# A change to a kernel

A Trainium2 kernel in raw Bass. Each change is traced through the code before it is run; then its result is given, and at the end why.

## The inputs

From the reference program:

~~~python
kernel_name = 'mk_seq_postln_d1_jaxref_r8_03d467'
~~~

The reference program's inputs, by name, type and shape:

~~~text
L0_attn_x: float32 [1, 2048, 128]
L0_attn_W_in: float32 [784, 128]
L0_attn_dt_W: float32 [16, 16]
L0_attn_dt_b: float32 [16]
L0_attn_A_log: float32 [16]
L0_attn_D_param: float32 [16]
L0_attn_W_out: float32 [128, 128]
L0_attn_norm_w: float32 [128]
L0_ffn_keys: float32 [16, 128]
L0_ffn_w1: float32 [16, 512, 128]
L0_ffn_b1: float32 [16, 512]
L0_ffn_w2: float32 [16, 128, 512]
L0_ffn_b2: float32 [16, 128]
L0_ffn_rw: float32 [16, 128]
L0_ffn_rb: float32 [16]
~~~

## The kernel

This version passes the check below. Parts that the changes do not touch are left out, as marked.

~~~python
from contextlib import ExitStack
import numpy as np
import concourse.bass as bass
from concourse import mybir
ALU = mybir.AluOpType
ACT = mybir.ActivationFunctionType
AX_X = mybir.AxisListType.X
F32 = mybir.dt.float32
BF16 = mybir.dt.bfloat16
I32 = mybir.dt.int32
U32 = mybir.dt.uint32
P = 128
D = 128
S = 2048
NT = S // P
H, HD, NS = 16, 8, 16
Q = 64
NC = P // Q
HH = H // 2
HQ = H // 4
# ... lines 21 to 28 stand in the diff
ROW = D + 3 * TOPK
RA, RI, RG = D, D + TOPK, D + 2 * TOPK
SKIP = float(4 * S * TOPK)
EPS_LN, EPS_RMS = 1e-5, 1e-6
class Step:
    def __init__(self, base, unroll, off, peeled):
        self.base, self.unroll, self.off, self.peeled = base, unroll, off, peeled
    def back(self, k):
        return Step(self.base, self.unroll, self.off - k, self.peeled)
    def val(self, mul=1, add=0):
        fixed = self.off * mul + add
        return fixed if self.peeled else self.base * (self.unroll * mul) + fixed
    def count(self):
        return self.val(1, 1)
    def slot(self, ring):
        return self.off % ring
# ... lines 45 to 50 stand in the diff
        return not self.peeled or self.off >= k
def run_steps(eng, body, n, unroll, lo, last, top=None):
    hi = lo + (n - lo) // unroll * unroll
    for s in range(lo):
        if top and s % unroll == 0:
            top(Step(0, unroll, s, True))
        body(Step(0, unroll, s, True))
    with eng.Fori(lo // unroll, hi // unroll) as i:
        if top:
            top(Step(i, unroll, 0, False))
        for u in range(unroll):
            body(Step(i, unroll, u, False))
    for s in range(hi, last):
        if top and s % unroll == 0:
            top(Step(0, unroll, s, True))
        body(Step(0, unroll, s, True))
# ... lines 67 to 71 left out
def const_table():
    p = np.arange(P)[:, None]
    cols = {}
    cols["ident"] = np.eye(P)
    same = (p // Q) == (np.arange(P)[None] // Q)
    cols["decay"] = same * ((p <= np.arange(P)[None]) * 1.0 - 0.5)
    cols["chunk0"] = np.repeat((p < Q) * 1.0, P, 1)
    cols["chunk1"] = np.repeat((p >= Q) * 1.0, P, 1)
    cols["before"] = (p < np.arange(P)[None]) * 1.0
    cols["ones"] = np.ones((P, P))
    cols["causal"] = (p % Q <= np.arange(Q)[None]) * 1.0
    cols["head4"] = (p % Q // NS == np.arange(HQ)[None]) * 1.0
    cols["head16"] = (p // NS == np.arange(H)[None] % HH) * 1.0
    cols["eids"] = np.tile(np.arange(E), (P, TOPK)) * 1.0
# ... lines 86 to 93 stand in the diff
        at[k] = (n, n + v.shape[1])
        n += v.shape[1]
        out.append(v.astype(np.float32))
    return at, np.ascontiguousarray(np.concatenate(out, 1))
SMALL = {"dt_b": (0, 16), "A_log": (16, 32), "D_param": (32, 48), "rb": (48, 64), "norm_w": (64, 65)}
def block_and_moe(nc, d, debug=None):
    at, _ = const_table()
    with ExitStack() as ctx:
        def sb(name, shape, dt=F32):
            return ctx.enter_context(nc.sbuf_tensor(name, shape, dt))
# ... lines 104 to 110 left out
        xT_all = sb("xT_all", [D, S])
# ... lines 112 to 115 left out
        kT = sb("kT", [D, 2, E])
        kw = sb("kw", [D, E])
        ksq = sb("ksq", [D, E])
        kb = sb("kb", [P, E])
        w1s = sb("w1s", [D, E, WB])
        w2s = sb("w2s", [P, E, FB, D])
# ... lines 122 to 124 left out
        def view(*shape):
            n = int(np.prod(shape))
            a = shared[:, used[0]:used[0] + n]
            used[0] += n
            if len(shape) > 1:
                names = " ".join("abcd"[:len(shape)])
                a = a.rearrange(f"p ({names}) -> p {names}", **dict(zip("abcd", shape)))
            return a
# ... lines 133 to 135 left out
        dtu, dta, dte, dtl, dts, dA = (view(NT * H) for n in range(6))
# ... lines 137 to 140 left out
        ts, gs, gx = view(NT, NC, H), view(NT * NC, H), view(NT * NC, H)
        gm = sb("gm", [P, NT * NC, H])
        before = sb("before", [P, P], BF16)
# ... lines 144 to 150 left out
        cb = [view(4, P), view(4, P)]
        cbd = [view(2, NC, HQ * Q) for i in range(2)]
        sc = [view(H, Q) for i in range(2)]
# ... lines 154 to 160 left out
        rows = two("rows", [P, ROW])
# ... lines 162 to 165 left out
        lg = two("lg", [P, E])
        v8, i8 = two("v8", [P, 8]), two("i8", [P, 8], U32)
        nv, gsum, gr = two("nv", [P, 1]), two("gsum", [P, 1]), two("gr", [P, 1])
        ge = two("ge", [P, TOPK])
        oh = two("oh", [P, TOPK, E])
        ohs = two("ohs", [P, TOPK, E])
# ... lines 172 to 181 stand in the diff
        tb = sb("tb", [P, 4, NBP])
        tbi = sb("tbi", [P, 2, NBP], I32)
        rowat = sb("rowat", [P, NBP])
        rp, g1, g2, pen = (sb(n, [P, NBP]) for n in ("rp", "g1", "g2", "pen"))
        warm = sb("warm", [P, 1])
        RB = 4
        used[0] = 0
# ... lines 189 to 194 stand in the diff
        idi = [sb(f"idi{i}", [P, 1], I32) for i in range(RB)]
        yb = [view(D), view(D)]
        yw = [view(D) for i in range(RB)]
        w1f, w2f = w1s[:].rearrange("p e f -> p (e f)"), w2s[:].rearrange("p e f d -> p (e f d)")
        def group_view(a, base, g, width):
            n = GT * width
            return a[:, base + g * n:base + (g + 1) * n].rearrange("p (t w) -> p t w", t=GT)
        y4 = [group_view(w1f, 0, g, TOPK * D) for g in range(NG)]
# ... lines 203 to 205 left out
        bank = [ctx.enter_context(nc.psum_tensor(f"bank{i}", [P, 512], F32)) for i in range(8)]
        xrows = nc.dram_tensor("xrows", (E * S, ROW), F32, kind="Internal").ap()
        yrows = nc.dram_tensor("yrows", (S * TOPK, D), F32, kind="Internal").ap()
        def c(name):
            return cst[:, at[name][0]:at[name][1]]
# ... lines 211 to 214 left out
        ld = {k: sem("ld_" + k) for k in "cst small dtlow xT0 xT1 xT2 xT3 win wout k x w1 w2 b2".split()}
# ... lines 216 to 225 left out
        sent = [sems(f"sent{k}", 2) for k in range(TOPK)]
        cnt_mm, c2, tb_mm, tab_done = (sem(n) for n in "cnt_mm c2 tb_mm tab_done".split())
        names3 = "bt_mm h_mm yb_mm bt_act w1_dve ht_act yb_dve yw_act c_id id_dve gt_dve"
        s3 = {n: sem(n) for n in names3.split()}
        got = sems("got", RB)
        put = sems("put", RB)
        names4 = "sum_fin c_fin sh_fin bn_fin ag_fin ve_fin pow_fin o_fin"
        sf = {n: sem(n) for n in names4.split()}
        y4in, oout = sems("y4in", NG), sem("oout")
        block = ctx.enter_context(nc.Block())
# ... lines 236 to 243 stand in the diff
        def _(sp):
            def load(k, dst, src):
                sp.dma_start(dst, src).then_inc(ld[k], 16)
            load("dtlow", dtlow[:], d["dtlow"])
            for g in range(4):
                load(f"xT{g}", xT_all[:, g * 4 * P:(g + 1) * 4 * P], d["xT"][:, g * 4 * P:(g + 1) * 4 * P])
            for k, dst in (("small", small), ("win", winT), ("cst", cst), ("k", kT), ("wout", woutT), ("x", x_all)):
                load(k, dst[:], d[{"win": "winT", "k": "kT", "wout": "woutT", "cst": "consts"}.get(k, k)])
            sp.wait_ge(zero_set, 1)
            sp.dma_start(xrows.rearrange("(e r) w -> r e w", e=E)[0:P, :, :],
                         zrow[:].unsqueeze(1).broadcast_to([P, E, ROW])).then_inc(zero_out, 16)
            sp.dma_start(w1s[:, :, 0:F + FB], d["w1T"]).then_inc(ld["w1"], 16)
            sp.dma_start(w1s[:, :, F + FB:WB], d["b2"].partition_broadcast(P).rearrange("p (e f) -> p e f", e=E)
                         ).then_inc(ld["b2"], 16)
            sp.dma_start(w2s[:], d["w2T"]).then_inc(ld["w2"], 16)
            sp.wait_ge(tab_done, 1)
            for k in range(TOPK):
                for j in range(2):
                    sp.wait_ge(sent[k][j], 16 * (NT // 2))
            def rows_in(s):
                b = s
                if not b.live(NBLK):
                    return
# ... lines 267 to 275 stand in the diff
                sp.dma_start(y4[g], yrows.rearrange("(g t p k) d -> g p t (k d)", g=NG, t=GT, k=TOPK)[g]
                             ).then_inc(y4in[g], 16)
        @block.tensor
        def _(pe):
            mm = pe.matmul
            pe.wait_ge(ld["dtlow"], 16)
            mm(bank[5][:, 0:H], dtlow[:, 0:D], dtlow[:, D:D + H], start=True, stop=True).then_inc(wc_mm, 1)
            pe.wait_ge(wc_cp, 1)
            for t in range(NT):
                if t % 4 == 0:
                    pe.wait_ge(ld[f"xT{t // 4}"], 16)
                m = mm(bank[6][:, t * H:(t + 1) * H], xT_all[:, t * P:(t + 1) * P], wdt[:, :], start=True, stop=True)
            m.then_inc(dtp_mm, 1)
            pe.wait_ge(wxd_done, 1)
            for t in range(NT):
                m = mm(bank[XD_BANKS[t // 4]][:, t % 4 * D:(t % 4 + 1) * D], xT_all[:, t * P:(t + 1) * P], wxd[:, :],
# ... lines 292 to 295 left out
            pe.wait_ge(ld["cst"], 16)
            mm(bank[7][:, 0:E], c("ones"), ksq[:, :], start=True, stop=True).then_inc(ksq_mm, 1)
            pe.wait_ge(s0v, 5)
            mm(bank[3][:, 0:NT * H], c("decay"), dA[:, :], start=True, stop=True)
            mm(bank[4][:, 0:256], c("chunk0"), dA[:, :], start=True, stop=True)
            mm(bank[4][:, 256:512], c("chunk1"), dA[:, :], start=True, stop=True).then_inc(dec_mm, 1)
            pe.wait_ge(xd_cp, 4)
            pe.wait_ge(kb_done, 1)
            for t in range(NT):
                m = mm(bank[Z_BANKS[t // 4]][:, t % 4 * D:(t % 4 + 1) * D], xT_all[:, t * P:(t + 1) * P],
# ... lines 306 to 308 left out
            def bank_of_z(t, n):
                if t.peeled and t.off == 0:
                    pe.wait_ge(sil_act, n)
            def project_cb(t):
                if t.had(1):
                    pe.wait_ge(s1["bd_act"], t.back(1).count())
                for k, c0 in enumerate((384, 512, 128, 256)):
                    m = mm(bank[2][:, k * P:(k + 1) * P], winT[:, c0:c0 + P], xT_all[:, bass.ds(t.val(P), P)],
# ... lines 317 to 324 left out
            def y_cross(t):
                b = t.slot(2)
                bank_of_z(t, 3)
                pe.wait_ge(s1["h_dve"], t.val(NC, 1))
# ... lines 329 to 331 left out
                for j in range(2):
                    for q in range(NC):
                        m = mm(bank[5][q * Q:(q + 1) * Q, j * 64:(j + 1) * 64], cb[b][:, j, q * Q:(q + 1) * Q],
                               hs[b][:, q, j, :], start=(j == 0), stop=False, skip_group_check=True)
                m.then_inc(s1["yc_mm"], 1)
            def y_intra(t, quarter):
                b = t.slot(2)
                for i in range(quarter * 4, quarter * 4 + 4):
# ... lines 340 to 342 left out
                    for q in range(NC):
                        r = slice(q * Q, (q + 1) * Q)
                        m = mm(bank[5][r, h * HD:(h + 1) * HD], sc[b][r, h, :], xz[b][r, q, h * HD:(h + 1) * HD],
                               start=False, stop=(i == H - 1), skip_group_check=True)
                if quarter == 3:
                    m.then_inc(s1["y_mm"], 1)
            def project(t):
# ... lines 350 to 354 left out
                mm(bank[b][:, 0:384], xT[b][:, :], winT[:, 0:384], start=True, stop=True).then_inc(s1["pj_mm"], 1)
            def tail_read(s):
                for done, t, mul, add in ((s1["res_dve"], s.back(4), 1, 1), (s1["lg_dve"], s.back(5), 1, 1),
                                          (s1["c_rb"], s.back(6), 5, 2)):
                    if t.live(NT):
                        pe.wait_ge(done, t.val(mul, add))
            def states(t):
# ... lines 362 to 365 left out
                if t.had(1):
                    pe.wait_ge(s1["c_st"], t.val(NC))
                for j in range(2):
                    m = mm(bank[7][:, j * P:(j + 1) * P], bs[b][:, j * P:(j + 1) * P],
                           xz[b][:, :, j * 64:(j + 1) * 64], start=True, stop=True)
                m.then_inc(s1["st_mm"], 1)
            def tail_free(s):
                if s.back(1).live(NT):
                    pe.wait_ge(s1["c_st"], s.back(1).val(NC, NC))
                else:
                    tail_read(s)
            def out_product(t):
                tail_free(t.back(-3))
                pe.wait_ge(s1["yt_act"], t.count())
                mm(bank[7][:, 256:384], yT[t.slot(2)][:, :], woutn[:, :], start=True, stop=True).then_inc(s1["wo_mm"], 1)
            def scores(t, j):
# ... lines 382 to 384 left out
                for q in range(NC):
                    for r in range(2):
                        half = slice(r * Q, (r + 1) * Q)
                        m = mm(bank[3 + r][q * Q:(q + 1) * Q, j * 256:(j + 1) * 256], cb[b][half, 2 + j, q * Q:(q + 1) * Q],
                               cbd[b][half, j, q, :], start=True, stop=True, skip_group_check=True)
# ... lines 390 to 398 left out
            def router(t):
                if t.peeled and not t.back(-1).live(NT):
                    tail_free(t.back(-4))
                pe.wait_ge(s1["x2t_act"], t.count())
                mm(bank[7][:, 384:384 + E], x2T[t.slot(2)][:, :], kw[:, :], start=True, stop=True).then_inc(s1["lg_mm"], 1)
            def positions(t):
                b = t.slot(2)
                if t.peeled and not t.back(-1).live(NT):
                    tail_free(t.back(-5))
                pe.wait_ge(s1["oh_dve"], t.count())
                if t.had(1):
                    pe.wait_ge(s1["c_rb"], t.back(1).val(5, 2))
                mm(bank[7][:, 400:400 + E], before[:, :], msk[b][:, :], start=True, stop=False)
                mm(bank[7][:, 400:400 + E], ones16[:, :], acc[b][:, :], start=False, stop=True).then_inc(s1["pos_mm"], 1)
# ... lines 413 to 415 left out
                         (lambda t: y_intra(t, 2), 2), (lambda t: scores(t, 1), 1), (x2_transpose, 4),
                         (lambda t: y_intra(t, 3), 2), (out_product, 3), (router, 4), (positions, 5))
                for fn, lag in order:
                    if s.back(lag).live(NT):
                        fn(s.back(lag))
            pe.wait_ge(ld["win"], 16)
            run_steps(pe, step, NT, 2, LO1, N1)
            pe.wait_ge(s1["c_rb"], (NT - 1) * 5 + 1)
            mm(bank[0][:, 0:E], ones16[:, :], acc[NT % 2][:, :], start=True, stop=True).then_inc(cnt_mm, 1)
            pe.wait_ge(c2, 18)
# ... lines 426 to 432 stand in the diff
            def hidden(b):
                u, w = b.slot(2), w1c[b.slot(RB)]
                pe.wait_ge(s3["bt_act"], b.count())
# ... lines 436 to 446 stand in the diff
                    pe.wait_ge(s3["yb_dve"], b.back(2).count())
                for f in range(FB):
                    m = mm(bank[5 + u][:, 0:D], hT[u][:, f * P:(f + 1) * P], w2s[:, bass.ds(ex, 1), f, :],
                           start=(f == 0), stop=(f == FB - 1))
                m.then_inc(s3["yb_mm"], 1)
            def step3(s):
                for fn, lag in ((rows_transpose, -1), (hidden, 0), (expert_out, 1)):
                    if s.back(lag).live(NBLK):
                        fn(s.back(lag))
            pe.wait_ge(tab_done, 1)
# ... lines 457 to 463 stand in the diff
            for g in range(NG):
                mm(bank[g][:, 0:GT * D].rearrange("p (t d) -> p t d", t=GT), ident,
                   x2_all[:, g * GT:(g + 1) * GT, :], start=True, stop=False)
            for g in range(NG):
                pe.wait_ge(y4in[g], 16)
                for k in (2, 3):
                    mm(bank[g][:, 0:GT * D].rearrange("p (t d) -> p t d", t=GT), ident,
                       y4[g][:, :, k * D:(k + 1) * D], start=False, stop=False)
                pe.wait_ge(sf["c_fin"], g + 1)
                mm(bank[g][:, 0:GT * D].rearrange("p (t d) -> p t d", t=GT), ident, s4[g],
                   start=False, stop=True).then_inc(sf["sum_fin"], 1)
        @block.vector
        def _(ve):
            tt, ts_, stt = ve.tensor_tensor, ve.tensor_scalar, ve.scalar_tensor_tensor
            ve.memset(zrow[:], 0.0).then_inc(zero_set, 1)
            for i in range(2):
# ... lines 480 to 485 stand in the diff
            ve.wait_ge(ld["small"], 16)
            ve.wait_ge(ld["win"], 16)
            tt(wxd[:].rearrange("p (h w) -> p h w", h=H), winT[:, 0:D].rearrange("p (h w) -> p h w", h=H),
               sm("D_param").unsqueeze(2).broadcast_to([P, H, HD]), ALU.mult).then_inc(wxd_done, 1)
            ve.wait_ge(ld["k"], 16)
            tt(ksq[:], kT[:, 0, :], kT[:, 0, :], ALU.mult).then_inc(ksq_done, 1)
            stt(out=kw[:], in0=kT[:, 0, :], scalar=2.0, in1=kT[:, 1, :], op0=ALU.mult, op1=ALU.add)
            ve.wait_ge(ld["cst"], 16)
            ve.tensor_copy(before[:], c("before"))
            ve.tensor_copy(ones16[:], c("ones")).then_inc(bf_done, 1)
            ve.wait_ge(ld["small"], 16)
# ... lines 497 to 499 left out
            def over_tiles(a):
                return a.unsqueeze(1).broadcast_to([P, NT, H])
            tt(v3(dtu), bank[6][:, 0:NT * H].rearrange("p (t h) -> p t h", t=NT), over_tiles(sm("dt_b")),
               ALU.add).then_inc(s0v, 1)
            ve.wait_ge(s0v, 1)
            stt(out=dta[:], in0=dtu[:], scalar=-1.0, in1=dtu[:], op0=ALU.mult, op1=ALU.min).then_inc(s0v, 1)
# ... lines 506 to 512 left out
            tt(kb[:], sm("rb"), bank[7][:, 0:E], ALU.subtract).then_inc(kb_done, 1)
            ve.wait_ge(ld["wout"], 16)
            ts_(woutn[:], woutT[:], sm("norm_w"), None, ALU.mult).then_inc(wo_done0, 1)
            ve.wait_ge(s0a, 3)
            stt(out=dts[:], in0=dtu[:], scalar=0.0, in1=dtl[:], op0=ALU.max, op1=ALU.add).then_inc(s0v, 1)
            ve.wait_ge(s0v, 3)
            stt(out=v3(dA), in0=v3(dts), scalar=-1.0, in1=over_tiles(expA[:]), op0=ALU.mult,
                op1=ALU.mult).then_inc(s0v, 2)
# ... lines 521 to 528 left out
            tt(gs[:, 0:NT * NC - 1, :], tsq[:, 0:NT * NC - 1, :], tsq[:, 1:NT * NC, :], ALU.add).then_inc(s0v, 1)
            ve.wait_ge(s0a, 5)
            tt(fB[:].rearrange("p t h -> p (t h)"), dts[:], fE[:], ALU.mult)
            ve.wait_ge(s0a, 6)
            tt(gm[:], gx[:], c("head16").unsqueeze(1).broadcast_to([P, NT * NC, H]), ALU.mult).then_inc(gm_done, 1)
            ve.wait_ge(gm_done, 1)
            def y_scale(t):
# ... lines 536 to 540 left out
                tt(by_head(yr[b][:]), by_head(bank[5][:, 0:D]), factor(fC, t), ALU.mult).then_inc(s1["y_sc"], 1)
            def y_add(t):
                b = t.slot(2)
                ve.wait_ge(s1["y_sc"], t.count())
                tt(yr[b][:], yr[b][:], of_tile(xd_all, t), ALU.add).then_inc(s1["y_add"], 1)
            def of_tile(a, t):
                return a[:, bass.ds(t.val(), 1), :].rearrange("p o d -> p (o d)")
            def by_head(a):
                return a.rearrange("p (h w) -> p h w", h=H)
            def factor(f, t, r=slice(0, P)):
                return f[r, bass.ds(t.val(), 1), :].rearrange("p o h -> p (o h)").unsqueeze(2).broadcast_to(
                    [r.stop - r.start, H, HD])
            def take_x(t):
# ... lines 554 to 557 left out
                for q in range(NC):
                    r = slice(q * Q, (q + 1) * Q)
                    m = tt(by_head(xz[b][r, q, :]), by_head(bank[b][r, 0:D]), factor(fB, t, r), ALU.mult)
# ... lines 561 to 563 left out
            def carry_sum(t, q):
# ... lines 565 to 568 left out
                if q == 1 or t.had(1):
                    ve.wait_ge(s1["h_dve"], t.val(NC, q))
                tt(st[q][:], hs[b][:, q, :, :], sv[:, :, q, :], ALU.add).then_inc(s1["c_st"], 1)
            def carry_scale(t, q):
# ... lines 573 to 576 left out
                ve.wait_ge(s1["c_st"], t.val(NC, q + 1))
                g = gm[:, bass.ds(t.val(NC, q), 1), :].rearrange("p o h -> p (o h)").unsqueeze(2)
                tt(states_after(t, q).rearrange("p j (h w) -> p (j h) w", h=HH),
                   st[q][:].rearrange("p j (h w) -> p (j h) w", h=HH),
                   g.broadcast_to([P, H, HD]), ALU.mult).then_inc(s1["h_dve"], 1)
            def residual(t):
# ... lines 583 to 589 left out
                tt(res[b][:], bank[7][:, 256:384], x_all[:, bass.ds(t.val(), 1), :].rearrange("p o d -> p (o d)"),
                   ALU.add).then_inc(s1["res_dve"], 1)
# ... lines 592 to 594 left out
            def res_moments(t):
                wait_apart(ve, [(s1["c_ln"], t.val(2, 1))], clr, 1)
                ve.bn_aggr(mv[t.slot(2)][:], bn[t.slot(2)][:]).then_inc(s1["c_ln"], 1)
            def res_var(t):
                ve.wait_ge(s1["c_ln"], t.val(2, 2))
                if t.had(2):
                    ve.wait_ge(s1["pow2"], t.back(2).count())
                ts_(vre[t.slot(2)][:], mv[t.slot(2)][:, 1:2], EPS_LN, None, ALU.add).then_inc(s1["ve_dve"], 1)
            def causal(t, j):
# ... lines 604 to 608 left out
                tt(heads, bank[3 + j][:, :].rearrange("p (j h i) -> p j h i", j=2, h=HQ),
                   c("causal").unsqueeze(1).unsqueeze(1).broadcast_to([P, 2, HQ, Q]), ALU.mult).then_inc(s1[f"sm{j}_dve"], 1)
            def mean_square(t):
# ... lines 612 to 615 left out
                ts_(ms[b][:], ss[b][:], 1.0 / D, EPS_RMS, ALU.mult, ALU.add).then_inc(s1["ms_dve"], 1)
            def gated(t):
# ... lines 618 to 623 left out
                stt(out=yg[b][:], in0=yr[b][:], scalar=rs[b][:, 0:1], in1=of_tile(sil_all, t), op0=ALU.mult,
                    op1=ALU.mult).then_inc(s1["yg_dve"], 1)
            def normed(t):
# ... lines 627 to 632 left out
                ts_(x2[b][:], res[b][:], mv[b][:, 0:1], rv[b][:, 0:1], ALU.subtract,
                    ALU.mult).then_inc(s1["x2_dve"], 1)
            def logits(t):
# ... lines 636 to 641 left out
                stt(out=lg[b][:], in0=bank[7][:, 384:384 + E], scalar=xsq[b][:, 0:1], in1=kb[:], op0=ALU.subtract,
                    op1=ALU.add).then_inc(s1["lg_dve"], 1)
# ... lines 644 to 648 left out
            def best_ids(t):
                b = t.slot(2)
                wait_apart(ve, [(s1["c_ra"], t.val(3, 1))], clr, 1)
                ve.max_index(i8[b][:], v8[b][:], lg[b][:]).then_inc(s1["c_ra"], 1)
                ts_(nv[b][:], v8[b][:, 0:1], -1.0, None, ALU.mult).then_inc(s1["gate_dve"], 1)
            def one_hot(t):
                b = t.slot(2)
                ve.wait_ge(s1["c_ra"], t.val(3, 2))
                tt(oh[b][:], c("eids").rearrange("p (k e) -> p k e", k=TOPK),
                   i8[b][:, 0:TOPK].unsqueeze(2).broadcast_to([P, TOPK, E]), ALU.is_equal).then_inc(s1["c_ra"], 1)
            def chosen(t):
                b = t.slot(2)
                ve.wait_ge(s1["c_ra"], t.val(3, 3))
                if t.had(2):
                    ve.wait_ge(s1["pos_mm"], t.back(2).count())
                with nc.allow_low_precision("0/1 values"):
                    ve.tensor_reduce(msk[b][:], oh[b][:].rearrange("p k e -> p e k"), AX_X, ALU.add).then_inc(s1["oh_dve"], 1)
            def pack_row(t):
                b = t.slot(2)
                if t.had(2):
                    for k in range(TOPK):
                        ve.wait_ge(sent[k][b], t.back(2).dma(2))
                ve.wait_ge(s1["oh_dve"], t.count())
                ve.tensor_copy(rows[b][:, RA:RI], i8[b][:, 0:TOPK])
                ve.tensor_copy(rows[b][:, RI:RG], c("tokid").rearrange("p (t k) -> p t k", t=NT)
                               [:, bass.ds(t.val(), 1), :].rearrange("p o k -> p (o k)"))
            def place(t):
                b = t.slot(2)
                ve.wait_ge(s1["pos_mm"], t.count())
                if t.had(1):
                    ve.wait_ge(s1["c_rb"], t.val(5))
                tt(acc[1 - b][:], acc[b][:], msk[b][:], ALU.add).then_inc(s1["c_rb"], 1)
                tt(pos[b][:], bank[7][:, 400:400 + E], c("ebase"), ALU.add).then_inc(s1["c_rb"], 1)
            def place_of_chosen(t):
                b = t.slot(2)
                ve.wait_ge(s1["c_rb"], t.val(5, 2))
                tt(ohs[b][:], oh[b][:], pos[b][:].unsqueeze(1).broadcast_to([P, TOPK, E]), ALU.mult).then_inc(s1["c_rb"], 1)
# ... lines 686 to 688 left out
            def slots(t):
                ve.wait_ge(s1["c_rb"], t.val(5, 3))
                ve.tensor_reduce(slf[t.slot(2)][:], ohs[t.slot(2)][:], AX_X, ALU.add).then_inc(s1["c_rb"], 1)
            def gates(t):
                b = t.slot(2)
                ve.wait_ge(s1["c_gate"], t.count())
                ts_(rows[b][:, RG:ROW], ge[b][:], gr[b][:, 0:1], None, ALU.mult).then_inc(s1["c_rb"], 1)
            def slots_out(t):
                ve.wait_ge(s1["c_rb"], t.val(5, 4))
                ve.tensor_copy(sli[t.slot(2)][:], slf[t.slot(2)][:]).then_inc(s1["slot_dve"], 1)
            def step(s):
                for fn, lag in ((residual, 4), (logits, 5), (place, 6), (res_stats, 4), (best, 5),
# ... lines 701 to 708 left out
                        fn(s.back(lag))
            ve.wait_ge(ld["x"], 16)
            ve.wait_ge(s0a, 6)
            run_steps(ve, step, NT, 2, LO1, N1)
            links = [0]
            def link(ins):
# ... lines 715 to 760 stand in the diff
                ve.wait_ge(s3["c_id"], b.count())
                if b.had(RB):
                    ve.wait_ge(s3["id_dve"], b.back(RB).count())
                    ve.wait_ge(s3["yw_act"], b.back(RB).count())
                ve.tensor_reduce(idg[r][:], sel8[u][:], AX_X, ALU.add).then_inc(s3["gt_dve"], 1)
            def row_ids(b):
                r = b.slot(RB)
# ... lines 768 to 779 stand in the diff
                u = b.slot(2)
# ... lines 781 to 786 stand in the diff
                    if s.back(lag).live(NBLK):
                        fn(s.back(lag))
# ... lines 789 to 795 stand in the diff
            def stats(g):
                ve.wait_ge(sf["sum_fin"], g + 1)
                for t in range(GT):
                    m = ve.bn_stats(bn4[:, g * GT + t, :], bank[g][:, t * D:(t + 1) * D])
                m.then_inc(sf["bn_fin"], 1)
            def moments(g):
# ... lines 802 to 805 left out
            def variances(g):
                r = slice(g * GT, (g + 1) * GT)
                ve.wait_ge(sf["ag_fin"], g + 1)
                ts_(ve4[:, r], mv4[:, r, 1:2].rearrange("p t o -> p (t o)"), EPS_LN, None, ALU.add).then_inc(sf["ve_fin"], 1)
            def shifts(g):
                r = slice(g * GT, (g + 1) * GT)
                ve.wait_ge(sf["pow_fin"], g + 1)
                stt(out=sh4[:, r], in0=mv4[:, r, 0:1].rearrange("p t o -> p (t o)"), scalar=-1.0, in1=rv4[:, r],
                    op0=ALU.mult, op1=ALU.mult).then_inc(sf["sh_fin"], 1)
# ... lines 815 to 819 left out
        def _(ac):
            act, cp = ac.activation, ACT.Copy
            def x_copy(t):
                if t.had(2):
                    ac.wait_ge(s1["pj_mm"], t.back(2).count())
                act(xT[t.slot(2)][:], xT_all[:, bass.ds(t.val(P), P)], cp).then_inc(s1["xt_act"], 1)
            ac.wait_ge(ld["xT0"], 16)
            x_copy(Step(0, 2, 0, True))
            x_copy(Step(0, 2, 1, True))
            ac.wait_ge(ld["small"], 16)
# ... lines 830 to 833 left out
            ac.wait_ge(ld["cst"], 16)
            act(dtl[:], dte[:], ACT.Ln, bias=c("ones")[:, 0:1]).then_inc(s0a, 1)
# ... lines 836 to 844 left out
            def x2_keep(t):
                ac.wait_ge(s1["x2_dve"], t.count())
                act(x2_all[:, bass.ds(t.val(), 1), :].rearrange("p o d -> p (o d)"), x2[t.slot(2)][:],
                    cp).then_inc(s1["x2k_act"], 1)
            def cb_copy(t):
# ... lines 850 to 852 left out
                if t.peeled and t.off == 0:
# ... lines 854 to 881 left out
            def row_copy(t):
                b = t.slot(2)
                ac.wait_ge(s1["x2k_act"], t.count())
                if t.had(2):
                    for k in range(TOPK):
                        ac.wait_ge(sent[k][b], t.back(2).dma(2))
                act(rows[b][:, 0:D], x2_all[:, bass.ds(t.val(), 1), :].rearrange("p o d -> p (o d)"),
# ... lines 889 to 897 left out
            def gate_exp(t):
                b = t.slot(2)
                ac.wait_ge(s1["gate_dve"], t.count())
                if t.had(2):
                    ac.wait_ge(s1["c_rb"], t.back(2).val(5, 5))
                act(ge[b][:], v8[b][:, 0:TOPK], ACT.Exp, bias=nv[b][:, 0:1], accum_out=gsum[b][:, 0:1]).then_inc(s1["ge_act"], 1)
# ... lines 904 to 908 left out
            run_steps(ac, step, NT - 2, 2, LO1, N1)
            act(warm[:], c("ones")[:, 0:1], ACT.Gelu)
            def bt_copy(b):
                ac.wait_ge(s3["bt_mm"], b.count())
                if b.had(2):
                    ac.wait_ge(s3["h_mm"], b.back(2).count())
                act(xbT[b.slot(2)][:], bank[0][:, 0:P], cp).then_inc(s3["bt_act"], 1)
            def gelu(b):
                u, w = b.slot(2), w1c[b.slot(RB)]
# ... lines 918 to 923 stand in the diff
                m.then_inc(s3["ht_act"], 1)
            def weigh(b):
                u, r = b.slot(2), b.slot(RB)
                ac.wait_ge(s3["yb_dve"], b.count())
                ac.wait_ge(s3["gt_dve"], b.count())
                if b.had(RB):
                    ac.wait_ge(put[r], b.back(RB).dma(RB))
                act(yw[r][:], yb[u][:], cp, scale=idg[r][:, 1:2]).then_inc(s3["yw_act"], 1)
            def step3(s):
                for fn, lag in ((bt_copy, -1), (gelu, 0), (weigh, 2)):
# ... lines 934 to 940 stand in the diff
                    at_t = g * GT + t
                    m = act(o4[g][:, t, :], bank[g][:, t * D:(t + 1) * D], ACT.Identity, scale=rv4[:, at_t:at_t + 1],
                            bias=sh4[:, at_t:at_t + 1])
                m.then_inc(sf["o_fin"], 1)
                ac.wait_ge(sf["o_fin"], g + 1)
                ac.dma_start(d["out"].rearrange("(g t p) d -> g p t d", g=NG, t=GT)[g], o4[g]).then_inc(oout, 16)
            ac.wait_ge(oout, 16 * NG)
        @block.gpsimd
        def _(po):
            po.wait_ge(ld["cst"], 16)
            mhalf = c("mhalf")[:, 0:1]
            def power(src, dst, ready, done, t):
                po.wait_ge(ready, t.count())
                po.tensor_tensor(dst[t.slot(2)][:], src[t.slot(2)][:], mhalf, ALU.pow).then_inc(done, 1)
            def pow_rms(t):
                if t.had(2):
                    po.wait_ge(s1["yg_dve"], t.back(2).count())
                power(ms, rs, s1["ms_dve"], s1["pow1"], t)
            def pow_ln(t):
                if t.had(2):
                    po.wait_ge(s1["x2_dve"], t.back(2).count())
                power(vre, rv, s1["ve_dve"], s1["pow2"], t)
            def send(t):
                b = t.slot(2)
                wait_apart(po, [(s1["slot_dve"], t.count()), (s1["row_act"], t.count())], zero_out, 16)
                for k in range(TOPK):
                    po.indirect_dma_start(out=xrows, out_offset=bass.IndirectOffsetOnAxis(ap=sli[b][:, k:k + 1], axis=0),
                                          in_=rows[b][:, :], in_offset=None).then_inc(sent[k][b], 16)
# ... lines 969 to 971 left out
                        fn(s.back(lag))
            po.wait_ge(zero_out, 16)
            run_steps(po, step, NT, 2, LO1, N1)
            def give(b):
                r = b.slot(RB)
                wait_apart(po, [(s3["yw_act"], b.count()), (s3["id_dve"], b.count())], zero_out, 16)
# ... lines 978 to 984 stand in the diff
                po.tensor_tensor(rv4[:, r], ve4[:, r], c("mhalf"), ALU.pow).then_inc(sf["pow_fin"], 1)
_OUT = ((1, 2048, 128), "float32")
def kernel(**inputs):
    import numpy as _np
    import concourse.bacc as _bacc
    from concourse import mybir as _mybir
# ... lines 991 to 994 left out
    def rep(v):
        return _np.broadcast_to(v[None, :], (P, v.shape[0]))
    def flat(v):
        return _np.ascontiguousarray(v)
    host = {
# ... lines 1000 to 1008 left out
        "w1T": flat(_np.concatenate([a["L0_ffn_w1"].transpose(2, 0, 1),
                                     a["L0_ffn_b1"].reshape(E, FB, P).transpose(2, 0, 1)], 2)),
        "w2T": flat(a["L0_ffn_w2"].transpose(2, 0, 1).reshape(FB, P, E, D).transpose(1, 2, 0, 3)),
# ... lines 1012 to 1015 left out
    d["out"] = nc.dram_tensor("out_0", (S, D), F32, kind="ExternalOutput").ap()
# ... lines 1017 to 1019 left out
~~~

## The check

Each version is built for the chip and then run in the instruction-level simulator with its race detector on. The run must end, and the outputs must be finite and agree with the reference within bounds. A version can fail by a data race, a semaphore race, a deadlock, NaN or inf, wrong values, a read of memory that it has not written, or a refusal by the build. The simulator fills memory that was never written with NaN and refuses most reads of bytes that still belong to an earlier tile. The race detector takes semaphore waits and drains, with what follows from them, as order. Queue order serves between TensorE's matmuls and transposes, except in the row-tile case below; on another engine it does not order a compute instruction's write after an earlier compute instruction's read, whatever the distance. It also counts as data races, when nothing orders them, two engines on one PSUM bank and 32-partition quadrant, reads included; two matmuls from different row tiles of one tiling mode into one bank and quadrant; and two Pool instructions in which different Q7 cores both read or both write the same 16 partitions, the cores being counted from each operand's start partition. A wait on an engine's compute instruction covers its earlier compute instructions. Most reads of SBUF or PSUM bytes last written under another tensor's name are refused, padding included.

## Change 1, to the kernel above

~~~diff
--- before.py
+++ after.py
@@ -21,8 +21,10 @@
 E, TOPK, F = 16, 4, 512
 HEADS = (0, 1, 2, 3, 8, 9, 10, 11, 4, 5, 6, 7, 12, 13, 14, 15)
 FB = F // P
-NBLK = S * TOPK // P + E - 1
-NBP = NBLK + 1
+NF, NM = S * TOPK // P, E // 2
+NBLK = NF + NM
+NBP = NF + 2 * NM
+HB = P // 2
 WB = F + FB + D
 GT = 2
 NG = NT // GT
@@ -45,6 +47,14 @@
     def dma(self, ring):
         turn = self.off // ring
         return 16 * (turn + 1) if self.peeled else self.base * (16 * (self.unroll // ring)) + 16 * (turn + 1)
+    def mixed(self):
+        return self.peeled and self.off >= NF
+    def entry(self, h):
+        return NF + 2 * (self.off - NF) + h
+    def rows_got(self, ring):
+        if not self.mixed():
+            return self.dma(ring)
+        return 16 * (NF // ring) + 32 * ((self.off - NF) // ring + 1)
     def live(self, n):
         return not self.peeled or 0 <= self.off < n
     def had(self, k):
@@ -86,8 +96,16 @@
     cols["ebase"] = np.tile(np.arange(E) * S, (P, 1)) * 1.0
     cols["tokid"] = (np.arange(NT)[None] * P + p)[:, :, None] * TOPK + np.arange(TOPK)[None, None] * 1.0
     cols["tokid"] = cols["tokid"].reshape(P, NT * TOPK)
+    half = (p >= NF) * 1.0
+    place = p - NF * half
     cols["part"] = p * 1.0
-    cols["part128"] = p * 128.0
+    cols["part64"] = p % HB * 1.0
+    cols["place"] = place
+    cols["rows"] = place * (P - HB * half)
+    cols["nlen"] = HB * half - P
+    cols["of_full"] = 1.0 - 3.0 * half
+    cols["of_half"] = half
+    cols["past_full"] = P * half
     cols["mhalf"] = np.full((P, 2), -0.5)
     at, out, n = {}, [], 0
     for k, v in cols.items():
@@ -172,10 +190,13 @@
         msk, acc = two("msk", [P, E], BF16), two("acc", [P, E], BF16)
         pos = two("pos", [P, E])
         slf, sli = two("slf", [P, TOPK]), two("sli", [P, TOPK], I32)
-        cnt, nbf, cum = sb("cnt", [P, E]), sb("nbf", [P, E]), sb("cum", [P, E])
-        cnti, nbi = sb("cnti", [P, E], I32), sb("nbi", [P, E], I32)
-        cmp_, cnb, eeq, cnn = (sb(n, [P, E]) for n in ("cmp_", "cnb", "eeq", "cnn"))
-        ev, ib, nb_ = sb("ev", [P, 1]), sb("ib", [P, 1]), sb("nb_", [P, 1])
+        nbf, cum = sb("nbf", [P, 2, E]), sb("cum", [P, E])
+        cnti, nbi = sb("cnti", [P, E], I32), sb("nbi", [P, 2, E], I32)
+        fulls, cumu, cumx = sb("fulls", [P, E + 1]), sb("cumu", [P, E]), sb("cumx", [P, E])
+        own = sb("own", [P, 2, E])
+        cmp_, cnb, eeq, cnn = sb("cmp_", [P, E]), sb("cnb", [P, E]), sb("eeq", [P, E]), sb("cnn", [P, 2, E])
+        ev, ib, nbg = sb("ev", [P, 1]), sb("ib", [P, 1]), sb("nbg", [P, 2])
+        em, pm = sb("em", [P, NM]), sb("pm", [P, NM])
         ecl, lo_, t1, t2 = (sb(n, [P, 1]) for n in ("ecl", "lo_", "t1", "t2"))
         stt_ = sb("stt_", [P, 1])
         dg = sb("dg", [P, 4, NBP])
@@ -189,6 +210,7 @@
         xb = [view(ROW) for i in range(RB)]
         xbT = [view(P), view(P)]
         w1c = [view(WB) for i in range(RB)]
+        w1d = [view(WB) for i in range(2)]
         hT = [view(F), view(F)]
         sel8 = two("sel8", [P, 2, TOPK])
         idg = [sb(f"idg{i}", [P, 2]) for i in range(RB)]
@@ -236,8 +258,10 @@
         N1, N3 = NT + 6, NBLK + 2
         LO1, LO3 = 8, 8
         def expert_of(engine, b):
+            return expert_at(engine, b.val())
+        def expert_at(engine, k):
             _, regs = nc.values_load_multi_w_load_instructions(
-                tbi[0:1, 0, bass.ds(b.val(), 1)], engines=[engine], min_val=0,
+                tbi[0:1, 0, bass.ds(k, 1)], engines=[engine], min_val=0,
                 max_val=E - 1, skip_runtime_bounds_check_because="the table holds counts cut to E - 1")
             return regs[0]
         @block.sync
@@ -267,9 +291,15 @@
                 if b.had(RB):
                     sp.wait_ge(s3["bt_mm"], b.back(RB).count())
                     sp.wait_ge(s3["gt_dve"], b.back(RB).count())
+                if b.mixed():
+                    for h in range(2):
+                        r = sp.value_load(tbi[0:1, 1, bass.ds(b.entry(h), 1)], min_val=0, max_val=E * S - HB)
+                        sp.dma_start(xb[b.slot(RB)][h * HB:(h + 1) * HB, :], xrows[bass.ds(r, HB), :]
+                                     ).then_inc(got[b.slot(RB)], 16)
+                    return
                 r = sp.value_load(tbi[0:1, 1, bass.ds(b.val(), 1)], min_val=0, max_val=E * S - P)
                 sp.dma_start(xb[b.slot(RB)][:], xrows[bass.ds(r, P), :]).then_inc(got[b.slot(RB)], 16)
-            run_steps(sp, rows_in, NBLK, 4, LO3, NBLK)
+            run_steps(sp, rows_in, NF, 4, LO3, NBLK)
             for j in range(RB):
                 sp.wait_ge(put[j], 16 * ((NBLK + RB - 1 - j) // RB))
             for g in range(NG):
@@ -426,7 +456,7 @@
             mm(bank[0][:, 64:64 + 4 * NBP], c("ones"), dg[:].rearrange("p k b -> p (k b)"),
                start=True, stop=True).then_inc(tb_mm, 1)
             def rows_transpose(b):
-                pe.wait_ge(got[b.slot(RB)], b.dma(RB))
+                pe.wait_ge(got[b.slot(RB)], b.rows_got(RB))
                 if b.had(1):
                     pe.wait_ge(s3["bt_act"], b.back(1).count())
                 pe.transpose(bank[0][:, 0:P], xb[b.slot(RB)][:, 0:D], ident).then_inc(s3["bt_mm"], 1)
@@ -436,11 +466,29 @@
                 pe.wait_ge(s3["w1_dve"], b.count())
                 if b.had(2):
                     pe.wait_ge(s3["ht_act"], b.back(2).count())
+                if b.mixed():
+                    for f in range(FB):
+                        for h, wh in enumerate((w, w1d[u])):
+                            m = mm(bank[1 + u][:, f * P + h * HB:f * P + (h + 1) * HB], wh[:, f * P:(f + 1) * P],
+                                   xbT[u][:, h * HB:(h + 1) * HB], start=True, stop=True, skip_group_check=True)
+                    m.then_inc(s3["h_mm"], 1)
+                    return
                 for f in range(FB):
                     m = mm(bank[1 + u][:, f * P:(f + 1) * P], w[:, f * P:(f + 1) * P], xbT[u][:, :], start=True, stop=True)
                 m.then_inc(s3["h_mm"], 1)
             def expert_out(b):
                 u = b.slot(2)
+                if b.mixed():
+                    exs = [expert_at(mybir.EngineType.PE, b.entry(h)) for h in range(2)]
+                    pe.wait_ge(s3["ht_act"], b.count())
+                    pe.wait_ge(s3["yb_dve"], b.back(2).count())
+                    for f in range(FB):
+                        for h in range(2):
+                            m = mm(bank[5 + u][h * HB:(h + 1) * HB, 0:D], hT[u][:, f * P + h * HB:f * P + (h + 1) * HB],
+                                   w2s[:, bass.ds(exs[h], 1), f, :], start=(f == 0), stop=(f == FB - 1),
+                                   skip_group_check=True)
+                    m.then_inc(s3["yb_mm"], 1)
+                    return
                 ex = expert_of(mybir.EngineType.PE, b)
                 pe.wait_ge(s3["ht_act"], b.count())
                 if b.had(2):
@@ -457,7 +505,7 @@
             pe.wait_ge(ld["w1"], 16)
             pe.wait_ge(ld["w2"], 16)
             rows_transpose(Step(0, 4, 0, True))
-            run_steps(pe, step3, NBLK - 4, 4, LO3, N3)
+            run_steps(pe, step3, NF - 1, 4, LO3, N3)
             pe.wait_ge(s3["bt_act"], NBLK)
             pe.wait_ge(s3["ht_act"], NBLK)
             pe.wait_ge(s3["yb_dve"], NBLK)
@@ -480,6 +528,7 @@
                 ve.memset(xz[i][:], 0.0)
                 ve.memset(acc[i][:], 0.0)
                 ve.memset(hs[i][:], 0.0)
+            ve.memset(fulls[:, 0:1], 0.0)
             ve.memset(gs[:, NT * NC - 1, :], 0.0).then_inc(clr, 1)
             ve.wait_ge(wc_mm, 1)
             ve.tensor_copy(wdt[:], bank[5][:, 0:H]).then_inc(wc_cp, 1)
@@ -715,46 +764,58 @@
                 links[0] += 1
                 ins.then_inc(c2, 1)
                 ve.wait_ge(c2, links[0])
-            def floor128(dst, src):
-                link(ts_(cnti[:], src, float(P - 1), None, ALU.add))
-                link(ts_(nbi[:], cnti[:], 7, None, ALU.arith_shift_right))
-                link(ve.tensor_copy(dst, nbi[:]))
+            cnt = own[:, 0, :]
             ve.wait_ge(cnt_mm, 1)
-            link(ve.tensor_copy(cnt[:], bank[0][:, 0:E]))
-            floor128(nbf[:], cnt[:])
-            link(ve.tensor_tensor_scan(cum[:], c("ones")[:, 0:E], nbf[:], 0.0, ALU.mult, ALU.add))
-            link(ts_(cmp_[:], cum[:], c("part"), None, ALU.is_le))
-            link(ve.tensor_reduce(ev[:], cmp_[:], AX_X, ALU.add))
-            link(tt(cnb[:], cmp_[:], nbf[:], ALU.mult))
-            link(ve.tensor_reduce(ib[:], cnb[:], AX_X, ALU.add))
+            link(ve.tensor_copy(cnt, bank[0][:, 0:E]))
+            link(ts_(cnti[:], cnt, float(HB - 1), None, ALU.add))
+            ts_(nbi[:, 0, :], cnti[:], 7, None, ALU.arith_shift_right)
+            link(ts_(nbi[:, 1, :], cnti[:], 6, None, ALU.arith_shift_right))
+            link(ve.tensor_copy(nbf[:], nbi[:]))
+            ve.tensor_tensor_scan(cumu[:], c("ones")[:, 0:E], nbf[:, 1, :], 0.0, ALU.mult, ALU.add)
+            link(ve.tensor_tensor_scan(cum[:], c("ones")[:, 0:E], nbf[:, 0, :], 0.0, ALU.mult, ALU.add))
+            link(ts_(fulls[:, 1:E + 1], cum[:], float(NF), None, ALU.min))
+            ts_(cumu[:], cumu[:], c("of_half"), None, ALU.mult)
+            link(tt(own[:, 1, :], fulls[:, 1:E + 1], fulls[:, 0:E], ALU.subtract))
+            link(stt(out=cumx[:], in0=fulls[:, 1:E + 1], scalar=c("of_full"), in1=cumu[:], op0=ALU.mult, op1=ALU.add))
+            link(ts_(cmp_[:], cumx[:], c("place"), None, ALU.is_le))
+            ve.tensor_reduce(ev[:], cmp_[:], AX_X, ALU.add)
+            link(tt(cnb[:], cmp_[:], cumx[:], ALU.mult))
+            ve.tensor_reduce(ib[:], cnb[:], AX_X, ALU.max)
             link(ts_(eeq[:], c("eids")[:, 0:E], ev[:, 0:1], None, ALU.is_equal))
-            link(tt(cnn[:], eeq[:], cnt[:], ALU.mult))
-            link(ve.tensor_reduce(nb_[:], cnn[:], AX_X, ALU.add))
-            link(ts_(ecl[:], ev[:], float(E - 1), None, ALU.min))
-            link(stt(out=lo_[:], in0=ib[:], scalar=-float(P), in1=c("part128"), op0=ALU.mult, op1=ALU.add))
-            link(stt(out=t1[:], in0=nb_[:], scalar=-float(P), in1=lo_[:], op0=ALU.add, op1=ALU.min))
+            ts_(ecl[:], ev[:], float(E - 1), None, ALU.min)
+            link(tt(cnn[:], eeq[:].unsqueeze(1).broadcast_to([P, 2, E]), own[:], ALU.mult))
+            stt(out=t2[:], in0=ib[:], scalar=c("nlen"), in1=c("rows"), op0=ALU.mult, op1=ALU.add)
+            link(ve.tensor_reduce(nbg[:], cnn[:], AX_X, ALU.add))
+            nb_ = nbg[:, 0:1]
+            link(stt(out=lo_[:], in0=nbg[:, 1:2], scalar=c("past_full"), in1=t2[:], op0=ALU.mult, op1=ALU.add))
+            link(stt(out=t1[:], in0=nb_, scalar=c("nlen"), in1=lo_[:], op0=ALU.add, op1=ALU.min))
             link(ts_(stt_[:], t1[:], 0.0, None, ALU.max))
-            for k, v in enumerate((ecl, stt_, lo_, nb_)):
+            for k, v in enumerate((ecl, stt_, lo_, nbg)):
                 m = ts_(dg[:, k, :], ident[:, 0:NBP], v[:, 0:1], None, ALU.mult)
             link(m)
-            link(ts_(t2[:], t1[:], 0.0, None, ALU.max))
             ve.wait_ge(tb_mm, 1)
             link(ve.tensor_copy(tb[:].rearrange("p k b -> p (k b)"), bank[0][:, 64:64 + 4 * NBP]))
             link(stt(out=rowat[:], in0=tb[:, 0, :], scalar=float(S), in1=tb[:, 1, :], op0=ALU.mult, op1=ALU.add))
             link(ve.tensor_copy(tbi[:, 0, :], tb[:, 0, :]))
             ve.tensor_copy(tbi[:, 1, :], rowat[:]).then_inc(tab_done, 1)
-            link(ts_(rp[:], tb[:, 1, :], c("part"), None, ALU.add))
+            ts_(rp[:, 0:NF], tb[:, 1, 0:NF], c("part"), None, ALU.add)
+            link(ts_(rp[:, NF:NBP], tb[:, 1, NF:NBP], c("part64"), None, ALU.add))
             link(tt(g1[:], rp[:], tb[:, 2, :], ALU.is_ge))
             link(tt(g2[:], rp[:], tb[:, 3, :], ALU.is_lt))
             link(tt(rp[:], g1[:], g2[:], ALU.mult))
             link(ts_(pen[:], rp[:], -SKIP, SKIP, ALU.mult, ALU.add))
+            for h in range(2):
+                r = slice(h * HB, (h + 1) * HB)
+                ve.tensor_copy(em[r, :], tb[r, 0, NF + h:NBP:2])
+                m = ve.tensor_copy(pm[r, :], pen[r, NF + h:NBP:2])
+            link(m)
             def ids(b):
                 u, r = b.slot(2), b.slot(RB)
                 x = xb[r]
-                ve.wait_ge(got[r], b.dma(RB))
+                ve.wait_ge(got[r], b.rows_got(RB))
                 if b.had(2):
                     ve.wait_ge(s3["gt_dve"], b.back(2).count())
-                eid = tb[:, 0, bass.ds(b.val(), 1)]
+                eid = em[:, b.off - NF:b.off - NF + 1] if b.mixed() else tb[:, 0, bass.ds(b.val(), 1)]
                 stt(out=sel8[u][:], in0=x[:, RA:RI].unsqueeze(1).broadcast_to([P, 2, TOPK]), scalar=eid,
                     in1=x[:, RI:ROW].rearrange("p (w k) -> p w k", w=2), op0=ALU.is_equal,
                     op1=ALU.mult).then_inc(s3["c_id"], 1)
@@ -768,12 +829,21 @@
                 ve.wait_ge(s3["gt_dve"], b.count())
                 if b.had(RB):
                     ve.wait_ge(put[r], b.back(RB).dma(RB))
-                tt(idi[r][:], idg[r][:, 0:1], pen[:, bass.ds(b.val(), 1)], ALU.add).then_inc(s3["id_dve"], 1)
+                skip = pm[:, b.off - NF:b.off - NF + 1] if b.mixed() else pen[:, bass.ds(b.val(), 1)]
+                tt(idi[r][:], idg[r][:, 0:1], skip, ALU.add).then_inc(s3["id_dve"], 1)
             def take_w1(b):
                 r = b.slot(RB)
                 if b.had(RB):
                     ve.wait_ge(s3["ht_act"], b.back(RB).count())
                     ve.wait_ge(s3["yb_dve"], b.back(RB).count())
+                if b.mixed():
+                    ve.wait_ge(s3["ht_act"], b.back(2).count())
+                    ve.wait_ge(s3["yb_dve"], b.back(2).count())
+                    for h, to in enumerate((w1c[r], w1d[b.slot(2)])):
+                        m = ve.tensor_copy(to[:], w1s[:, bass.ds(expert_at(mybir.EngineType.DVE, b.entry(h)), 1), :]
+                                           .rearrange("p o f -> p (o f)"))
+                    m.then_inc(s3["w1_dve"], 1)
+                    return
                 ve.tensor_copy(w1c[r][:], w1s[:, bass.ds(expert_of(mybir.EngineType.DVE, b), 1), :].rearrange("p o f -> p (o f)")
                                ).then_inc(s3["w1_dve"], 1)
             def out_bias(b):
@@ -781,6 +851,12 @@
                 ve.wait_ge(s3["yb_mm"], b.count())
                 if b.had(2):
                     ve.wait_ge(s3["yw_act"], b.back(2).count())
+                if b.mixed():
+                    for h, wh in enumerate((w1c[b.slot(RB)], w1d[u])):
+                        r = slice(h * HB, (h + 1) * HB)
+                        m = tt(yb[u][r, :], bank[5 + u][r, 0:D], wh[r, F + FB:WB], ALU.add)
+                    m.then_inc(s3["yb_dve"], 1)
+                    return
                 tt(yb[u][:], bank[5 + u][:, 0:D], w1c[b.slot(RB)][:, F + FB:WB], ALU.add).then_inc(s3["yb_dve"], 1)
             def step3(s):
                 for fn, lag in ((ids, 0), (take_w1, -1), (row_ids, 2), (out_bias, 2)):
@@ -789,7 +865,7 @@
             ve.wait_ge(ld["w1"], 16)
             ve.wait_ge(ld["b2"], 16)
             take_w1(Step(0, 4, 0, True))
-            run_steps(ve, step3, NBLK - 4, 4, LO3, N3)
+            run_steps(ve, step3, NF - 1, 4, LO3, N3)
             def sums(g):
                 ve.wait_ge(y4in[g], 16)
                 tt(s4[g], y4[g][:, :, 0:D], y4[g][:, :, D:2 * D], ALU.add).then_inc(sf["c_fin"], 1)
@@ -918,6 +994,13 @@
                 ac.wait_ge(s3["h_mm"], b.count())
                 if b.had(2):
                     ac.wait_ge(s3["yb_mm"], b.back(2).count())
+                if b.mixed():
+                    for f in range(FB):
+                        for h, wh in enumerate((w, w1d[u])):
+                            at_h = slice(f * P + h * HB, f * P + (h + 1) * HB)
+                            m = act(hT[u][:, at_h], bank[1 + u][:, at_h], ACT.Gelu, bias=wh[:, F + f:F + f + 1])
+                    m.then_inc(s3["ht_act"], 1)
+                    return
                 for f in range(FB):
                     m = act(hT[u][:, f * P:(f + 1) * P], bank[1 + u][:, f * P:(f + 1) * P], ACT.Gelu,
                             bias=w[:, F + f:F + f + 1])
@@ -934,7 +1017,7 @@
                     if s.back(lag).live(NBLK):
                         fn(s.back(lag))
             bt_copy(Step(0, 4, 0, True))
-            run_steps(ac, step3, NBLK - 4, 4, LO3, N3)
+            run_steps(ac, step3, NF - 1, 4, LO3, N3)
             for g in range(NG):
                 ac.wait_ge(sf["sh_fin"], g + 1)
                 for t in range(GT):
@@ -978,7 +1061,7 @@
                 po.indirect_dma_start(out=yrows, out_offset=bass.IndirectOffsetOnAxis(ap=idi[r][:, 0:1], axis=0),
                                       in_=yw[r][:, :], in_offset=None, bounds_check=S * TOPK - 1,
                                       oob_is_err=False).then_inc(put[r], 16)
-            run_steps(po, give, NBLK, 4, LO3, NBLK)
+            run_steps(po, give, NF, 4, LO3, NBLK)
             for g in range(NG):
                 r = slice(g * GT, (g + 1) * GT)
                 po.wait_ge(sf["ve_fin"], g + 1)
~~~

### Trace

1. Hunks in order.
   - Constants: NF = 64, NM = 8, NBLK = 72, NBP = 80, HB = 64. Step gains `mixed`, `entry` and `rows_got`.
   - Constant columns: `part128` goes; `part64`, `place`, `rows`, `nlen`, `of_full`, `of_half` and `past_full` come.
   - Buffers: the table tiles are reshaped; `fulls`, `cumu`, `cumx`, `own`, `nbg`, `em`, `pm` and views `w1d` are new.
   - SP: two 64-row loads per mixed block on `got`.
   - PE: half matmuls into banks 1+u and 5+u, and changed loop bounds.
   - VE: the table build with semaphore `c2`, then `ids`, `row_ids`, `take_w1` and `out_bias`.
   - ACT: `gelu` in halves. Pool: loop bound only.

2. Loop bounds. SP and Pool call `run_steps(..., NF, 4, 8, NBLK)`: hi = 8 + 56 = 64, so the dynamic loop holds blocks 8 to 63, and 64 to 71 are peeled. PE, VE and ACT pass NF - 1 = 63: hi = 8 + 52 = 60. Step 59 calls the lag -1 functions on block 60, which is still full. Peeled steps run from 60 to 73. `return self.peeled and self.off >= NF` therefore never meets a mixed block inside a dynamic loop.

3. Semaphore `got`. Slot 0 receives 16 per full block over 16 turns, which is 256. Block 64 then adds 32, giving 288; `16 * (NF // ring) + 32 * (0 + 1)` = 288. Block 68 gives 320 on both sides. Before block 68 loads, SP waits for `bt_mm` and `gt_dve` of block 64, which follow the wait on 288. The counts agree.

4. Table arithmetic. `cnti` = count + 63; a shift by 7 gives the full blocks, a shift by 6 the half units. For a count of 200: 263 >> 7 = 2 and 263 >> 6 = 4, so there are no halves. For a count of 150: 1 full and 3 units, leaving one half. The sum of full blocks may pass 64, and `min` with NF cuts it. The units are at most (8192 + 16*63)/64, so 143; after 128 are covered, 15 halves remain, which fit 16 entries. Below the cut each expert leaves at most one half. For partitions from 64 up, `cumx` = cumu - 2*fulls, which is right, and `lo_` = 128*own full blocks + 64*(place - ib). The values hold.

5. Order among the unlinked Vector instructions. `ev` is unlinked, but the linked `cnb` after it is waited on before `eeq` reads `ev`. `ib` is covered by the link on `eeq` before `t2` reads it. `t2` is covered by the link on `nbg` before `lo_`. `cumu` in place is covered by the link on `own` before `cumx`. `fulls[:, 0:1]` is set before the instruction that increments `clr`, far ahead of its reader. Each read has a wait behind its writer.

6. Count of `c2`. `link` does `links[0] += 1`, `ins.then_inc(c2, 1)` and `ve.wait_ge(c2, links[0])`. PE has, unchanged and just before the table matmul, `pe.wait_ge(c2, 18)`. Does the new chain still reach 18 before Vector needs that matmul?
   - Before the change: cnt 1; `floor128` 2, 3, 4; cum 5; cmp_ 6; ev 7; cnb 8; ib 9; eeq 10; cnn 11; nb_ 12; ecl 13; lo_ 14; t1 15; stt_ 16; the last `dg` 17; t2 18. Only then comes `ve.wait_ge(tb_mm, 1)`. The constant 18 matches.
   - After: cnt 1; cnti 2; the second nbi 3; nbf 4; cum 5; fulls 6; own 7; cumx 8; cmp_ 9; cnb 10; eeq 11; cnn 12; nbg 13; lo_ 14; t1 15; stt_ 16; `link(m)` on dg 17. The line `link(ts_(t2[:], t1[:], 0.0, None, ALU.max))` is removed.

7. Following the 17. After `link(m)` Vector meets `ve.wait_ge(tb_mm, 1)`. `tb_mm` is incremented only by the matmul `mm(bank[0][:, 64:64 + 4 * NBP], c("ones"), ...)`, which stands behind `pe.wait_ge(c2, 18)`. The next increment of `c2` is `link(ve.tensor_copy(tb[:]...))`, behind the wait on `tb_mm`. Is there another source for the eighteenth? `c2` is created among the third-phase semaphores, and every printed increment of it is in `link`; the whole chain stands in the diff, and no printed line on another engine increments it. The two waits form a cycle: PE needs 18, Vector holds at 17. SP then stays at `sp.wait_ge(tab_done, 1)`, since `tab_done` also follows `tb_mm`.

8. Could the hunk on PE have changed the constant? That hunk starts with the second line of the `mm` shown as context, after the wait, and changes only `rows_transpose`. The 18 stays.

9. Remaining places, briefly. The table matmul writes columns 64 to 383 of bank 0, within 512 fp32. `expert_out` writes partitions 0-63 and 64-127 of bank 5+u with disjoint quadrants, so each half's start flag clears only its own quadrants, as the Trainium skill's PSUM page describes the zero region. The half matmuls in `hidden` are single ones with disjoint columns and do not accumulate. `w1d` has two slots, and `take_w1` waits for `ht_act` and `yb_dve` of the block two back before rewriting one. The phase's views total 560*4/4 + 256 + 2576 + 1288 + 1024 + 256 + 512 = 6472 floats, counting xb as four of 140; the size of the shared region stands in left-out lines.

10. Weighing. The build has no evident refusal: operands are [P, 1] scalars and partition starts are 0 or 64. No race or unwritten read appears in the first phase, which is unchanged apart from one memset. The mismatch of 17 against 18 is met on every schedule, at the start of the table build and before any mixed block runs. The forecast is a deadlock between PE on `c2` and Vector on `tb_mm`.

Verdict before the run: it deadlocks (chance of passing: 3 in 100).

### Result

The version was refused by the build.

~~~text
AssertionError: matmul with a register-addressed operand needs every operand at partition 0; out starts at partition 64
  line 508, in _: run_steps(pe, step3, NF - 1, 4, LO3, N3)
  line 76, in run_steps: body(Step(0, unroll, s, True))
  line 503, in step3: fn(s.back(lag))
  line 487, in expert_out: m = mm(bank[5 + u][h * HB:(h + 1) * HB, 0:D], hT[u][:, f * P + h * HB:f * P + (h + 1) * HB],
~~~

## Trying a fix

The build refuses `expert_out` at the first mixed block. There `w2s[:, bass.ds(exs[h], 1), f, :]` is register-addressed, and for h = 1 the out `bank[5 + u][h * HB:(h + 1) * HB, 0:D]` starts at partition 64. Products over all 128 rows, one expert per column range, keep every operand at partition 0 and need no copy of `w2s`; `out_bias` picks the halves. With h outermost, neither start flag cuts an open group. Two faults lie behind. Steps 6 and 7 give the `c2` mismatch, 17 against 18. `take_w1(b)` runs at step b - 1 and waits for `yb_dve` of b - 2, which Vector issues only at step b. `w1d` thus needs RB slots, whose waits already stand.

~~~diff
--- before.py
+++ after.py
@@ -211,5 +211,5 @@
         xbT = [view(P), view(P)]
         w1c = [view(WB) for i in range(RB)]
-        w1d = [view(WB) for i in range(2)]
+        w1d = [view(WB) for i in range(RB)]
         hT = [view(F), view(F)]
         sel8 = two("sel8", [P, 2, TOPK])
@@ -453,5 +453,5 @@
             pe.wait_ge(s1["c_rb"], (NT - 1) * 5 + 1)
             mm(bank[0][:, 0:E], ones16[:, :], acc[NT % 2][:, :], start=True, stop=True).then_inc(cnt_mm, 1)
-            pe.wait_ge(c2, 18)
+            pe.wait_ge(c2, 17)
             mm(bank[0][:, 64:64 + 4 * NBP], c("ones"), dg[:].rearrange("p k b -> p (k b)"),
                start=True, stop=True).then_inc(tb_mm, 1)
@@ -469,5 +469,5 @@
                 if b.mixed():
                     for f in range(FB):
-                        for h, wh in enumerate((w, w1d[u])):
+                        for h, wh in enumerate((w, w1d[b.slot(RB)])):
                             m = mm(bank[1 + u][:, f * P + h * HB:f * P + (h + 1) * HB], wh[:, f * P:(f + 1) * P],
                                    xbT[u][:, h * HB:(h + 1) * HB], start=True, stop=True, skip_group_check=True)
@@ -483,9 +483,8 @@
                     pe.wait_ge(s3["ht_act"], b.count())
                     pe.wait_ge(s3["yb_dve"], b.back(2).count())
-                    for f in range(FB):
-                        for h in range(2):
-                            m = mm(bank[5 + u][h * HB:(h + 1) * HB, 0:D], hT[u][:, f * P + h * HB:f * P + (h + 1) * HB],
-                                   w2s[:, bass.ds(exs[h], 1), f, :], start=(f == 0), stop=(f == FB - 1),
-                                   skip_group_check=True)
+                    for h in range(2):
+                        for f in range(FB):
+                            m = mm(bank[5 + u][:, h * D:(h + 1) * D], hT[u][:, f * P:(f + 1) * P],
+                                   w2s[:, bass.ds(exs[h], 1), f, :], start=(f == 0), stop=(f == FB - 1))
                     m.then_inc(s3["yb_mm"], 1)
                     return
@@ -838,7 +837,5 @@
                     ve.wait_ge(s3["yb_dve"], b.back(RB).count())
                 if b.mixed():
-                    ve.wait_ge(s3["ht_act"], b.back(2).count())
-                    ve.wait_ge(s3["yb_dve"], b.back(2).count())
-                    for h, to in enumerate((w1c[r], w1d[b.slot(2)])):
+                    for h, to in enumerate((w1c[r], w1d[r])):
                         m = ve.tensor_copy(to[:], w1s[:, bass.ds(expert_at(mybir.EngineType.DVE, b.entry(h)), 1), :]
                                            .rearrange("p o f -> p (o f)"))
@@ -853,7 +850,7 @@
                     ve.wait_ge(s3["yw_act"], b.back(2).count())
                 if b.mixed():
-                    for h, wh in enumerate((w1c[b.slot(RB)], w1d[u])):
+                    for h, wh in enumerate((w1c[b.slot(RB)], w1d[b.slot(RB)])):
                         r = slice(h * HB, (h + 1) * HB)
-                        m = tt(yb[u][r, :], bank[5 + u][r, 0:D], wh[r, F + FB:WB], ALU.add)
+                        m = tt(yb[u][r, :], bank[5 + u][r, h * D:(h + 1) * D], wh[r, F + FB:WB], ALU.add)
                     m.then_inc(s3["yb_dve"], 1)
                     return
@@ -997,5 +994,5 @@
                 if b.mixed():
                     for f in range(FB):
-                        for h, wh in enumerate((w, w1d[u])):
+                        for h, wh in enumerate((w, w1d[b.slot(RB)])):
                             at_h = slice(f * P + h * HB, f * P + (h + 1) * HB)
                             m = act(hT[u][:, at_h], bank[1 + u][:, at_h], ACT.Gelu, bias=wh[:, F + f:F + f + 1])
~~~

All register-addressed matmuls now start at partition 0, and 256 columns fit one bank. The table wait matches the 17 links, and `take_w1` waits only for blocks Vector has already finished. Two more `w1d` slots raise the views from 6472 to 7760 floats. What remains is another hidden fault in the mixed blocks, such as register use or a left-out helper. A pass is more likely than not. Chance of passing: 77 in 100.

The patched version passed the check.

The pass bears out the patch as a whole; the patched version was not run on a chip, and no run tested a hunk alone. The patch cures the fault. It gives up half-row products in `expert_out`: each expert now multiplies all 128 rows, and half of each result goes unread. The size of the shared region stands in left-out lines, so that the views fit it was likely, not read.

## Why change 1 failed

The deciding rule comes from the build's message: beside a register-addressed operand, every operand of the matmul must start at partition 0. The passing kernel kept to it. Its `expert_out` also addressed `w2s` by register, but wrote `bank[5 + u][:, 0:D]`, and its printed outputs at partition 64, in `y_cross`, `y_intra` and `scores`, use operands at static slots.

For the wait in `take_w1` the rule is that an in-order engine cannot wait for an increment that its own later instruction makes.

On a chip. The build refuses this version, so no program exists and nothing reaches a chip.

The trace in hindsight. Step 9 judged `expert_out` only by quadrants and start flags, and step 10 passed the build because "partition starts are 0 or 64". Neither asked whether a register-addressed operand may accompany an output at 64. The printed `bass.ds(exs[h], 1)` beside `h * HB` showed the pairing, which the passing kernel's printed lines never use; the rule itself appears only in the message.

The count in steps 6 and 7 holds: a deadlock by the code (not run alone). The patched version waits for 17.

Step 8 misplaces the start of its hunk, which shows the first line of that `mm`; its conclusion stands.

Step 9 quotes the slots and waits of `w1d` correctly, but does not ask whether those waits can be met. In `step3`, `take_w1` has lag -1 and `out_bias` lag 2. At s = 63, `take_w1` of block 64 waits for `yb_dve` to reach 63, the count of block 62, whose `out_bias` is issued at s = 64 on the same engine: a second deadlock by the code (not run alone). The patched version drops that wait.

To carry over. When a change moves a matmul's output or another operand off partition 0, as a split into partition halves does, check how each operand is addressed: by this build's message, a register-addressed operand requires every operand to start at partition 0.
When a step waits on its own engine's work, compare the lags of the two functions: the awaited work must be issued first.
